# A change to a kernel

A Trainium2 kernel in Tile for eight cores. Each change is traced through the code before it is run; then its result is given, and at the end why.

## The inputs

From the reference program:

~~~python
kernel_name = 'mk_hybrid_d1_jaxref_r4_762c19'
~~~

The reference program's inputs, by name, type and shape, before any split over the cores:

~~~text
L0_attn_a_x: bfloat16 [8, 512, 256]
L0_attn_a_W_in: bfloat16 [256, 1160]
L0_attn_a_W_out: bfloat16 [512, 256]
L0_attn_a_dt_bias: bfloat16 [8]
L0_attn_a_A_log: bfloat16 [8]
L0_attn_a_D_skip: bfloat16 [8]
L0_attn_a_norm_weight: bfloat16 [512]
L0_attn_b_Wq: bfloat16 [256, 256]
L0_attn_b_Wk: bfloat16 [256, 256]
L0_attn_b_Wv: bfloat16 [256, 256]
L0_attn_b_Wb: bfloat16 [256, 8]
L0_attn_b_ln_w: bfloat16 [256]
L0_attn_b_ln_b: bfloat16 [256]
L0_ffn_w1_w: bfloat16 [1024, 256]
L0_ffn_w1_s: bfloat16 [1024]
L0_ffn_w2_w: bfloat16 [1024, 256]
L0_ffn_w2_s: bfloat16 [1024]
L0_ffn_h1_w: bfloat16 [1024, 1024]
L0_ffn_h1_s: bfloat16 [1024]
L0_ffn_h2_w: bfloat16 [1024, 1024]
L0_ffn_h2_s: bfloat16 [1024]
L0_ffn_w3_w: bfloat16 [256, 1024]
L0_ffn_w3_s: bfloat16 [256]
~~~

## The kernel

This version passes the check below.

~~~python
import math
import concourse.bass as bass
from concourse import mybir
BF = mybir.dt.bfloat16
F32 = mybir.dt.float32
ALU = mybir.AluOpType
ACT = mybir.ActivationFunctionType
AX = mybir.AxisListType
CORES = ("core_a", "core_b", "hbm")
GROUPS = [list(range(8))]
def input_shard_spec():
    return {
        "L0_attn_a_x": (CORES, None, None),
        "L0_ffn_w1_w": (CORES, None),
        "L0_ffn_w2_w": (CORES, None),
        "L0_ffn_h1_w": (CORES, None),
        "L0_ffn_h2_w": (CORES, None),
        "L0_ffn_w3_w": (None, CORES),
        "L0_ffn_w1_s": (CORES,),
        "L0_ffn_w2_s": (CORES,),
        "L0_ffn_h1_s": (CORES,),
        "L0_ffn_h2_s": (CORES,),
    }
class K:
    pass
def bc(ap, shape):
    return ap.to_broadcast(shape)
def kernel(tc, ins, outs):
    nc = tc.nc
    with (
        tc.tile_pool(name="const", bufs=1) as cp,
        tc.tile_pool(name="work", bufs=2) as wp,
        tc.tile_pool(name="ps", bufs=1, space=bass.MemoryType.PSUM) as pp,
    ):
        with tc.block(schedule_with_timeline_sim=True):
            _body(tc, nc, ins, outs, cp, wp, pp)
def _body(tc, nc, ins, outs, cp, wp, pp):
    V, S, G, T = nc.vector, nc.scalar, nc.gpsimd, nc.tensor
    I = {k.replace("L0_", ""): v[tuple(slice(None) for _ in v.shape)] for k, v in ins.items()}
    BANKS = {"ffn": 3, "A0": 1, "B0": 1, "A1": 1, "B1": 1, "s": 1}
    def ps(tag, name):
        return pp.tile([128, 512], F32, tag=tag, bufs=BANKS[tag], name=name)
    def tps(tag, name):
        return pp.tile([128, 8, 128], BF, tag=tag, bufs=BANKS[tag], name=name)
    S.preload_act_table_set("natural_log_exp_and_others")
    x_bf = cp.tile([128, 4, 256], BF, name="x_bf")
    xv = I["attn_a_x"].rearrange("b (c p) d -> p (b c) d", p=128)
    for j in range(2):
        nc.sync.dma_start(out=x_bf[:, 2 * j:2 * j + 2], in_=xv[:, 2 * j:2 * j + 2])
    win = cp.tile([128, 2, 1160], BF, name="win")
    winv = I["attn_a_W_in"].rearrange("(k p) n -> p k n", p=128)
    nc.scalar.dma_start(out=win[:, :, 1024:1160], in_=winv[:, :, 1024:1160])
    nc.scalar.dma_start(out=win[:, :, 0:1024], in_=winv[:, :, 0:1024])
    wn = {}
    for nm, cols in (("w1", 256), ("w2", 256), ("h1", 1024), ("h2", 1024)):
        wn[nm] = wp.tile([128, cols], BF, name="n_" + nm, tag="Off") if cols == 1024 else cp.tile([128, cols], BF, name="n_" + nm)
        nc.sync.dma_start(out=wn[nm][:], in_=I["ffn_" + nm + "_w"])
        wn[nm + "s"] = cp.tile([128, 1], BF, name="s_" + nm)
        nc.sync.dma_start(out=wn[nm + "s"][:], in_=I["ffn_" + nm + "_s"].rearrange("(p o) -> p o", o=1))
    wn["w3"] = cp.tile([128, 2, 128], BF, name="n_w3")
    nc.sync.dma_start(out=wn["w3"][:], in_=I["ffn_w3_w"].rearrange("(m p) i -> p m i", p=128))
    wn["w3s"] = cp.tile([128, 2], BF, name="s_w3")
    nc.sync.dma_start(out=wn["w3s"][:], in_=I["ffn_w3_s"].rearrange("(m p) -> p m", p=128))
    alog = cp.tile([128, 8], BF, name="alog")
    nc.scalar.dma_start(out=alog[:], in_=I["attn_a_A_log"].partition_broadcast(128))
    dtb = cp.tile([128, 8], BF, name="dtb")
    nc.scalar.dma_start(out=dtb[:], in_=I["attn_a_dt_bias"].partition_broadcast(128))
    dsk = cp.tile([128, 8], BF, name="dsk")
    nc.sync.dma_start(out=dsk[:], in_=I["attn_a_D_skip"].partition_broadcast(128))
    wout_n = wp.tile([128, 4, 256], BF, name="wout_n", tag="Tb")
    nc.sync.dma_start(out=wout_n[:], in_=I["attn_a_W_out"].rearrange("(k p) n -> p k n", p=128))
    nw = cp.tile([128, 4], BF, name="nw")
    nc.sync.dma_start(out=nw[:], in_=I["attn_a_norm_weight"].rearrange("(k p) -> p k", p=128))
    wqkv = cp.tile([128, 2, 776], BF, name="wqkv")
    for lo, hi, nm in ((0, 256, "Wk"), (256, 264, "Wb"), (264, 520, "Wv"), (520, 776, "Wq")):
        nc.sync.dma_start(out=wqkv[:, :, lo:hi], in_=I["attn_b_" + nm].rearrange("(k p) n -> p k n", p=128))
    lnw = cp.tile([128, 256], BF, name="lnw")
    nc.sync.dma_start(out=lnw[:], in_=I["attn_b_ln_w"].partition_broadcast(128))
    lnb = cp.tile([128, 256], BF, name="lnb")
    nc.sync.dma_start(out=lnb[:], in_=I["attn_b_ln_b"].partition_broadcast(128))
    epsb = cp.tile([128, 1], F32, name="epsb")
    G.memset(epsb[:], 1e-5)
    ident = cp.tile([128, 128], BF, name="ident")
    G.memset(ident[:], 0.0)
    G.affine_select(out=ident[:], in_=ident[:], pattern=[[-1, 128]], compare_op=ALU.not_equal, fill=1.0, base=0, channel_multiplier=1)
    ones32 = cp.tile([128, 128], F32, name="ones32")
    G.memset(ones32[:], 1.0)
    utri = cp.tile([128, 128], F32, name="utri")
    G.affine_select(out=utri[:], in_=ones32[:], pattern=[[1, 128]], compare_op=ALU.is_ge, fill=0.0, base=0, channel_multiplier=-1)
    s3 = cp.tile([96, 32], BF, name="s3")
    G.memset(s3[:], 0.0)
    for m in range(3):
        G.affine_select(out=s3[:], in_=s3[:], pattern=[[-1, 32]], compare_op=ALU.not_equal, fill=1.0, base=-32 * m, channel_multiplier=1)
    freq = cp.tile([128, 16], F32, name="freq")
    for i in range(16):
        V.memset(freq[:, i:i + 1], float(10000.0 ** (-i / 16.0) / (2 * math.pi)))
    hpi = cp.tile([128, 1], F32, name="hpi")
    V.memset(hpi[:], 1.5707960)
    mhalf = cp.tile([128, 16], F32, name="mhalf")
    V.memset(mhalf[:], -0.5)
    maskneg = cp.tile([128, 128], BF, name="maskneg")
    G.memset(maskneg[:], 0.0)
    G.affine_select(out=maskneg[:], in_=maskneg[:], pattern=[[1, 128]], compare_op=ALU.is_ge, fill=-1e30, base=0, channel_multiplier=-1)
    def rstd_of(var_ap, name, stream, scale=1.0):
        t = wp.tile([128, 1], F32, name="ve_" + name, tag="ve_" + stream)
        V.tensor_scalar(out=t[:], in0=var_ap, scalar1=scale, scalar2=1e-5, op0=ALU.mult, op1=ALU.add)
        r = wp.tile([128, 1], F32, name="rs_" + name, tag="rs_" + stream)
        G.tensor_tensor(out=r[:], in0=t[:], in1=mhalf[:, 0:1], op=ALU.pow)
        return r
    def ln_stats(src, name, stream):
        st = wp.tile([128, 6], F32, name="st_" + name, tag="st_" + stream)
        V.bn_stats(out=st[:], in_=src)
        mv = wp.tile([128, 2], F32, name="mv_" + name, tag="mv_" + stream)
        V.bn_aggr(out=mv[:], in_=st[:])
        return mv, rstd_of(mv[:, 1:2], name, stream)
    def norm_T(src, mean, r, name, stream, tag, pool=None):
        xn = wp.tile([128, 256], BF, name="xn_" + name, tag="xn_" + stream)
        V.tensor_scalar(out=xn[:], in0=src, scalar1=mean, scalar2=r, op0=ALU.subtract, op1=ALU.mult)
        p = tps(tag, "trp_" + name)
        for k in range(2):
            T.transpose(p[:, k, :], xn[:, k * 128:(k + 1) * 128], ident[:])
        if pool is not None:
            xT = pool.tile([128, 2, 128], BF, name="xT_" + name)
        else:
            xT = wp.tile([128, 2, 128], BF, name="xT_" + name, tag="xT_" + stream)
        S.copy(out=xT[:], in_=p[:, 0:2, :])
        return xT
    def ln_T(src, name, stream, tag):
        mv, r = ln_stats(src, name, stream)
        return norm_T(src, mv[:, 0:1], r[:], name, stream, tag)
    mva = cp.tile([128, 4, 2], F32, name="mva")
    every = {}
    nblk = {"w1": 2, "w2": 2, "h1": 8, "h2": 8, "w3": 2}
    mine = {n: wp.tile([128, b * 128], BF, name="mine_" + n, tag="NT") if b == 8 else cp.tile([128, b * 128], BF, name="mine_" + n) for n, b in (("w12", 4), ("h1", 8), ("h2", 8), ("w3", 2))}
    for n, b in (("w12", 4), ("h1", 8), ("h2", 8), ("w3", 2)):
        every[n] = cp.tile([128, 8, b * 128], BF, name="ev_" + n)
    sf = {}
    WT = {}
    def scale_w(nm):
        src = wn[nm]
        if nm == "w3":
            for m in range(2):
                V.tensor_scalar_mul(out=src[:, m, :], in0=src[:, m, :], scalar1=sf[nm][:, m:m + 1])
        else:
            V.tensor_scalar_mul(out=src[:], in0=src[:], scalar1=sf[nm][:])
    def tr_w(dst, parts, tag):
        p = tps(tag, "wt_" + dst)
        o = 0
        for nm in parts:
            for j in range(nblk[nm]):
                s_ = wn[nm][:, j, :] if nm == "w3" else wn[nm][:, j * 128:(j + 1) * 128]
                T.transpose(p[:, o, :], s_, ident[:])
                o += 1
        WT[dst] = (p, o)
    def ev_w(dst):
        p, o = WT[dst]
        S.copy(out=mine[dst][:], in_=p[:, 0:o, :].rearrange("p a b -> p (a b)"))
    sz = cp.tile([128, 4, 512], BF, name="sz")
    L = cp.tile([128, 4, 2, 4, 128], BF, name="L")
    for nm in ("w1", "w2", "h1", "h2", "w3"):
        sf[nm] = cp.tile([128, 2 if nm == "w3" else 1], F32, name="sf_" + nm)
        G.tensor_scalar_mul(out=sf[nm][:], in0=wn[nm + "s"][:], scalar1=0.5 if nm == "w2" else 1.0)
    nwf = cp.tile([128, 4], F32, name="nwf")
    G.tensor_copy(out=nwf[:], in_=nw[:])
    wout = cp.tile([128, 4, 256], BF, name="wout")
    dskx = cp.tile([128, 8, 64], BF, name="dskx")
    G.tensor_copy(out=dskx[:], in_=bc(dsk[:].unsqueeze(2), [128, 8, 64]))
    dt = cp.tile([128, 4, 8], F32, name="dt")
    bcs = cp.tile([128, 4, 128], BF, name="bcs")
    rv = cp.tile([128, 4, 2, 2, 16], BF, name="rv")
    rw = cp.tile([128, 4, 2, 2, 16], BF, name="rw")
    cosd = cp.tile([128, 32, 16], BF, name="cosd")
    sind = cp.tile([128, 32, 16], BF, name="sind")
    edec = cp.tile([128, 32], F32, name="edec")
    etot = cp.tile([128, 32], F32, name="etot")
    wdec = cp.tile([128, 32], F32, name="wdec")
    etp = cp.tile([128, 4, 4], F32, name="etp")
    TT = cp.tile([96, 128], BF, name="TT")
    TN = cp.tile([96, 128], BF, name="TN")
    xT = []
    Sst = cp.tile([128, 4, 64], F32, name="Sst")
    Sbd = cp.tile([128, 4, 128], BF, name="Sbd")
    G.memset(Sbd[:], 0.0)
    res = cp.tile([128, 4, 256], F32, name="res")
    last_exp = [None]
    def decay(c, pars=(0, 1)):
        for par in pars:
            lp = ps("ffn", f"lp{c}{par}")
            for hp in range(4):
                q = c * 8 + hp * 2 + par
                T.matmul(lp[:, hp * 128:(hp + 1) * 128], bc(s3[:, q:q + 1], [96, 128]), TN[:], start=(hp == 0), stop=False)
            s3v = s3[:, c * 8:(c + 1) * 8].rearrange("p (a two) -> p a two", two=2)[:, :, par]
            T.matmul(lp[:], TT[:], bc(s3v.unsqueeze(2), [96, 4, 128]), start=False, stop=False)
            T.matmul(lp[:], ident[:], bc(maskneg[:].unsqueeze(1), [128, 4, 128]), start=False, stop=True)
            last_exp[0] = S.activation(out=L[:, c, par].rearrange("p a t -> p (a t)"), in_=lp[:], func=ACT.Exp)
    xs_d, br_d, bT_d = {}, {}, {}
    def mamba_x(c):
        A = f"A{c % 2}"
        xp = ps(A, f"xs{c}")
        for k in range(2):
            T.matmul(xp[:], xT[c][:, k, :], win[:, k, 512:1024], start=(k == 0), stop=(k == 1))
        xdt = wp.tile([128, 8, 64], BF, name=f"xdt{c}", tag="xdt")
        xpv = xp[:].rearrange("p (h n) -> p h n", h=8)
        V.tensor_tensor(out=xdt[:], in0=xpv, in1=bc(dt[:, c, :].unsqueeze(2), [128, 8, 64]), op=ALU.mult)
        xsk = wp.tile([128, 8, 64], BF, name=f"xsk{c}", tag="xsk")
        V.tensor_tensor(out=xsk[:], in0=xpv, in1=dskx[:], op=ALU.mult)
        xs_d[c] = (xdt, xsk)
    def mamba_rot(c, after_first=None):
        br = wp.tile([128, 2, 8, 64], BF, name=f"br{c}", tag="br")
        cc_ = bc(cosd[:, c * 8:(c + 1) * 8].unsqueeze(2), [128, 8, 2, 16])
        ss_ = bc(sind[:, c * 8:(c + 1) * 8].unsqueeze(2), [128, 8, 2, 16])
        t1 = wp.tile([128, 2, 8, 2, 16], BF, name=f"t1{c}", tag="t1")
        t2 = wp.tile([128, 2, 8, 2, 16], BF, name=f"t2{c}", tag="t2")
        for q in range(2):
            (G if c > 1 else V).tensor_tensor(out=t2[:, q], in0=ss_, in1=bc(rw[:, c, q].unsqueeze(1), [128, 8, 2, 16]), op=ALU.mult)
            G.tensor_copy(out=br[:, q, :, 32:64], in_=bc(bcs[:, c, q * 64 + 32:q * 64 + 64].unsqueeze(1), [128, 8, 32]))
        if after_first is not None:
            after_first()
        for q in range(2):
            V.tensor_tensor(out=t1[:, q], in0=cc_, in1=bc(rv[:, c, q].unsqueeze(1), [128, 8, 2, 16]), op=ALU.mult)
            V.tensor_tensor(out=br[:, q, :, 0:32], in0=t1[:, q].rearrange("p h e i -> p h (e i)"), in1=t2[:, q].rearrange("p h e i -> p h (e i)"), op=ALU.add)
        br_d[c] = br
    def mamba_T(c):
        br = br_d[c]
        tp = tps(f"B{c % 2}", f"btp{c}")
        for j in range(8):
            T.transpose(tp[:, j, :], br[:, j // 4, (j % 4) * 2:(j % 4) * 2 + 2, :].rearrange("p h n -> p (h n)"), ident[:])
        bT = wp.tile([128, 2, 4, 128], BF, name=f"bT{c}", tag="bT")
        bT_d[c] = (bT, tp)
    def mamba_bT(c):
        bT, tp = bT_d[c]
        (V.tensor_copy if c == 0 else S.copy)(out=bT[:].rearrange("p q a t -> p (q a) t"), in_=tp[:])
    def mamba_main(c):
        A, B = f"A{c % 2}", f"B{c % 2}"
        xdt, xsk = xs_d[c]
        br, bT = br_d[c], bT_d[c][0]
        M = wp.tile([128, 2, 4, 128], BF, name=f"M{c}", tag="M")
        scp = [ps((A, B)[par], f"sc{c}{par}") for par in range(2)]
        for hp in range(4):
            for par in range(2):
                rows = slice(64 * par, 64 * par + 64)
                T.matmul(scp[par][:, hp * 128:(hp + 1) * 128], bT[rows, 0, hp, :], bT[rows, 1, hp, :], start=True, stop=True)
        for par in range(2):
            V.tensor_tensor(out=M[:, par].rearrange("p a t -> p (a t)"), in0=scp[par][:], in1=L[:, c, par].rearrange("p a t -> p (a t)"), op=ALU.mult)
        if c > 0:
            cd = wp.tile([128, 8, 64], BF, name=f"cd{c}", tag="cd")
            G.tensor_tensor(out=cd[:], in0=br[:, 1], in1=bc(edec[:, c * 8:(c + 1) * 8].unsqueeze(2), [128, 8, 64]), op=ALU.mult)
            tp2 = tps("s", f"cdp{c}")
            for j in range(4):
                T.transpose(tp2[:, j, :], cd[:, 2 * j:2 * j + 2, :].rearrange("p h n -> p (h n)"), ident[:])
            cdT = wp.tile([128, 4, 128], BF, name=f"cdT{c}", tag="cdT")
            S.copy(out=cdT[:], in_=tp2[:, 0:4, :])
        yp = ps(A, f"y{c}")
        T.matmul(yp[:], ident[:], xsk[:].rearrange("p h n -> p (h n)"), start=True, stop=False)
        if c > 0:
            for hp in range(4):
                T.matmul(yp[:, hp * 128:(hp + 1) * 128], cdT[:, hp, :], Sbd[:, hp, :], start=False, stop=False)
        for h in range(8):
            T.matmul(yp[:, h * 64:(h + 1) * 64], M[:, h % 2, h // 2, :], xdt[:, h, :], start=False, stop=(h == 7))
        if c == 0:
            for k in range(4):
                V.tensor_scalar_mul(out=wout[:, k, :], in0=wout_n[:, k, :], scalar1=nwf[:, k:k + 1])
        def state_up():
            xw = wp.tile([128, 8, 64], BF, name=f"xw{c}", tag="xw")
            G.tensor_tensor(out=xw[:], in0=xdt[:], in1=bc(wdec[:, c * 8:(c + 1) * 8].unsqueeze(2), [128, 8, 64]), op=ALU.mult)
            sp_ = ps("s", f"st{c}")
            for hp in range(4):
                T.matmul(sp_[:, hp * 128:(hp + 1) * 128], br[:, 0, 2 * hp:2 * hp + 2, :].rearrange("p h n -> p (h n)"),
                         xw[:, 2 * hp:2 * hp + 2, :].rearrange("p h n -> p (h n)"), start=True, stop=True)
            spv = sp_[:].rearrange("p (a n) -> p a n", a=4)
            if c > 0:
                V.tensor_tensor(out=Sst[:], in0=Sst[:], in1=bc(etp[:, c, :].unsqueeze(2), [128, 4, 64]), op=ALU.mult)
                V.tensor_add(out=Sst[0:64], in0=spv[0:64, :, 0:64], in1=Sst[0:64])
                V.tensor_add(out=Sst[64:128], in0=spv[64:128, :, 64:128], in1=Sst[64:128])
            else:
                V.tensor_copy(out=Sst[0:64], in_=spv[0:64, :, 0:64])
                V.tensor_copy(out=Sst[64:128], in_=spv[64:128, :, 64:128])
            G.tensor_copy(out=Sbd[0:64, :, 0:64], in_=Sst[0:64])
            G.tensor_copy(out=Sbd[64:128, :, 64:128], in_=Sst[64:128])
        if 0 < c < 3:
            state_up()
        g = wp.tile([128, 512], BF, name=f"g{c}", tag="g")
        V.tensor_tensor(out=g[:], in0=yp[:], in1=sz[:, c, :], op=ALU.mult)
        if c == 0:
            state_up()
        g2 = wp.tile([128, 512], BF, name=f"g2{c}", tag="ot")
        ssq = wp.tile([128, 1], F32, name=f"ssq{c}", tag="ssq")
        S.activation(out=g2[:], in_=g[:], func=ACT.Square, accum_out=ssq[:])
        rr = rstd_of(ssq[:], f"rms{c}", "m", scale=1.0 / 512)
        tp3 = tps(B, f"gtp{c}")
        for k in range(4):
            T.transpose(tp3[:, k, :], g[:, k * 128:(k + 1) * 128], ident[:])
        gT = wp.tile([128, 4, 128], BF, name=f"gT{c}", tag="gT")
        S.copy(out=gT[:], in_=tp3[:, 0:4, :])
        op = ps(A, f"op{c}")
        for k in range(4):
            T.matmul(op[:, 0:256], gT[:, k, :], wout[:, k, :], start=(k == 0), stop=(k == 3))
        V.scalar_tensor_tensor(out=res[:, c, :], in0=op[:, 0:256], scalar=rr[:], in1=x_bf[:, c, :], op0=ALU.mult, op1=ALU.add)
    def mamba(c):
        mamba_x(c)
        mamba_rot(c)
        mamba_T(c)
        mamba_bT(c)
        mamba_main(c)
    ET = mybir.EngineType
    with tc.manual_schedule(engines={ET.Activation, ET.PE, ET.DVE}):
        for c in range(4):
            st = wp.tile([128, 6], F32, name=f"st_a{c}", tag="st_a")
            V.bn_stats(out=st[:], in_=x_bf[:, c, :])
            V.bn_aggr(out=mva[:, c, :], in_=st[:])
        lnv = cp.tile([128, 4], F32, name="lnv")
        ra = cp.tile([128, 4], F32, name="ra")
        S.activation(out=lnv[:], in_=mva[:, :, 1], func=ACT.Ln, bias=epsb[:])
        S.activation(out=ra[:], in_=lnv[:], func=ACT.Exp, scale=-0.5)
        xT += [norm_T(x_bf[:, c, :], mva[:, c, 0:1], ra[:, c:c + 1], f"a{c}", "a", "ffn", pool=cp) for c in range(4)]
        av = cp.tile([128, 8], F32, name="av")
        S.activation(out=av[:], in_=alog[:], func=ACT.Exp)
        scale_w("w1")
        scale_w("w2")
        dtu = cp.tile([128, 4, 8], F32, name="dtu")
        bcp = []
        for c in range(4):
            p = ps(("A0", "B0", "A1", "B1")[c], f"bcp{c}")
            bcp.append(p)
            for k in range(2):
                T.matmul(p[:, 0:136], xT[c][:, k, :], win[:, k, 1024:1160], start=(k == 0), stop=(k == 1))
            V.tensor_tensor(out=dtu[:, c, :], in0=p[:, 128:136], in1=dtb[:], op=ALU.add)
        sp = cp.tile([128, 32], F32, name="sp")
        dtu_f = dtu[:].rearrange("p c h -> p (c h)")
        dt_f = dt[:].rearrange("p c h -> p (c h)")
        V.scalar_tensor_tensor(out=sp[:], in0=dtu_f, scalar=-1.0, in1=dtu_f, op0=ALU.mult, op1=ALU.min)
        S.activation(out=sp[:], in_=sp[:], func=ACT.Exp)
        S.activation(out=sp[:], in_=sp[:], func=ACT.Ln, bias=1.0)
        tr_w("w12", ("w1", "w2"), "s")
        zp = {}
        def zmm(c):
            zp[c] = ps("ffn", f"zp{c}")
            for k in range(2):
                T.matmul(zp[c][:], xT[c][:, k, :], win[:, k, 0:512], start=(k == 0), stop=(k == 1))
        scale_w("h1")
        V.scalar_tensor_tensor(out=dt_f, in0=dtu_f, scalar=0.0, in1=sp[:], op0=ALU.max, op1=ALU.add)
        adt = cp.tile([128, 4, 8], F32, name="adt")
        V.tensor_tensor(out=adt[:], in0=dt[:], in1=bc(av[:].unsqueeze(1), [128, 4, 8]), op=ALU.mult)
        dpre = cp.tile([128, 4, 8], F32, name="dpre")
        V.memset(dpre[:, 0, :], 0.0)
        for c in range(1, 4):
            V.tensor_add(out=dpre[:, c, :], in0=dpre[:, c - 1, :], in1=dt[:, c - 1, :])
        mamba_x(0)
        scale_w("h2")
        adt_f = adt[:].rearrange("p c h -> p (c h)")
        ev_w("w12")
        for c in range(4):
            S.copy(out=bcs[:, c, :], in_=bcp[c][:, 0:128])
        cum = ps("s", "cum")
        T.matmul(cum[:, 0:32], utri[:], adt_f, start=True, stop=True)
        T.matmul(cum[:, 64:96], ones32[:], adt_f, start=True, stop=True)
        T.matmul(cum[:, 32:64], utri[:], dt_f, start=True, stop=False)
        T.matmul(cum[:, 32:64], ones32[:], dpre[:].rearrange("p c h -> p (c h)"), start=False, stop=True)
        cums = cp.tile([128, 96], F32, name="cums")
        V.tensor_copy(out=cums[:], in_=cum[:, 0:96])
        tl, th, tt = cums[:, 0:32], cums[:, 32:64], cums[:, 64:96]
        MAGIC = 12582912.0
        ang = wp.tile([128, 32, 16], F32, name="ang", tag="PT")
        rnd = wp.tile([128, 32, 16], F32, name="rnd", tag="PT")
        fs = wp.tile([128, 32, 16], F32, name="fs", tag="A16")
        fc = wp.tile([128, 32, 16], F32, name="fc", tag="A16")
        def rot_s(lo, hi):
            n = hi - lo
            V.tensor_tensor(out=ang[:, lo:hi], in0=bc(th[:, lo:hi].unsqueeze(2), [128, n, 16]), in1=bc(freq[:].unsqueeze(1), [128, n, 16]), op=ALU.mult)
            V.tensor_scalar(out=rnd[:, lo:hi], in0=ang[:, lo:hi], scalar1=MAGIC, scalar2=None, op0=ALU.add)
            V.scalar_tensor_tensor(out=fs[:, lo:hi], in0=rnd[:, lo:hi], scalar=-MAGIC, in1=ang[:, lo:hi], op0=ALU.add, op1=ALU.subtract)
        def rot_c(lo, hi):
            V.tensor_scalar(out=rnd[:, lo:hi], in0=ang[:, lo:hi], scalar1=0.25, scalar2=MAGIC, op0=ALU.add, op1=ALU.add)
            V.scalar_tensor_tensor(out=fc[:, lo:hi], in0=rnd[:, lo:hi], scalar=-MAGIC, in1=ang[:, lo:hi], op0=ALU.add, op1=ALU.subtract)
        def sincos(lo, hi):
            S.activation(out=sind[:, lo:hi], in_=fs[:, lo:hi], func=ACT.Sin, scale=-6.283185)
            S.activation(out=cosd[:, lo:hi], in_=fc[:, lo:hi], func=ACT.Sin, scale=-6.283185, bias=hpi[:])
        wdec_i = cp.tile([128, 32], F32, name="wdec_i")
        S.activation(out=edec[:], in_=tl, func=ACT.Exp, scale=-1.0)
        S.activation(out=etot[:], in_=tt, func=ACT.Exp, scale=-1.0)
        V.tensor_tensor(out=wdec_i[:], in0=tl, in1=tt, op=ALU.subtract)
        S.activation(out=wdec[:], in_=wdec_i[:], func=ACT.Exp)
        tr_w("h1", ("h1",), "A1")
        S.preload_act_table_set("silu_and_others")
        rot_s(0, 8)
        rot_c(0, 8)
        sincos(0, 8)
        zmm(0)
        S.activation(out=sz[:, 0, :], in_=zp[0][:], func=ACT.Silu)
        tsp = cp.tile([128, 96], BF, name="tsp")
        tr1 = cp.tile([128, 32], F32, name="tr1")
        V.tensor_copy(out=tsp[:, 0:32], in_=tl)
        V.tensor_tensor(out=tr1[:], in0=tl, in1=tsp[:, 0:32], op=ALU.subtract)
        V.tensor_copy(out=tsp[:, 32:64], in_=tr1[:])
        V.tensor_tensor(out=tsp[:, 64:96], in0=tr1[:], in1=tsp[:, 32:64], op=ALU.subtract)
        tpp = tps("s", "tpp")
        T.transpose(tpp[:96, 0, :], tsp[:], ident[:])
        ev_w("h1")
        tr_w("h2", ("h2",), "B1")
        ev_w("h2")
        def tn():
            V.tensor_copy(out=TT[:], in_=tpp[:96, 0, :])
            V.tensor_scalar_mul(out=TN[:], in0=tpp[:96, 0, :], scalar1=-1.0)
        bcv = bcs[:].rearrange("p c (q n) -> p (c q) n", q=2)[:, :, 0:32].rearrange("p cq (i e) -> p cq i e", e=2)
        rvf = rv[:].rearrange("p c q e i -> p (c q) e i")
        rwf = rw[:].rearrange("p c q e i -> p (c q) e i")
        G.tensor_copy(out=rvf[:, :, 0, :], in_=bcv[:, :, :, 0])
        G.tensor_copy(out=rvf[:, :, 1, :], in_=bcv[:, :, :, 1])
        G.tensor_copy(out=rwf[:, :, 0, :], in_=bcv[:, :, :, 1])
        G.tensor_scalar_mul(out=rwf[:, :, 1, :], in0=bcv[:, :, :, 0], scalar1=-1.0)
        mamba_rot(0, tn)
        S.preload_act_table_set("natural_log_exp_and_others")
        decay(0, (0,))
        mamba_T(0)
        decay(0, (1,))
        rot_s(8, 32)
        scale_w("w3")
        mamba_bT(0)
        tr_w("w3", ("w3",), "A1")
        ev_w("w3")
        mamba_main(0)
    rot_c(8, 32)
    with tc.issue_after(last_exp[0].ins if hasattr(last_exp[0], "ins") else last_exp[0]), tc.manual_schedule(engines={ET.Activation}):
        S.preload_act_table_set("silu_and_others")
        sincos(8, 32)
        for c in range(1, 4):
            zmm(c)
            S.activation(out=sz[:, c, :], in_=zp[c][:], func=ACT.Silu)
        S.preload_act_table_set("exp_and_others")
        for c in range(1, 4):
            decay(c)
        S.preload_act_table_set("gelu_and_others")
    etv = etot[:].rearrange("p (c a two) -> p c a two", c=4, two=2)
    G.tensor_copy(out=etp[0:64], in_=etv[0:64, :, :, 0])
    G.tensor_copy(out=etp[64:128], in_=etv[64:128, :, :, 1])
    onesb = cp.tile([128, 128], BF, name="onesb")
    G.memset(onesb[:], 1.0)
    negb = cp.tile([128, 128], BF, name="negb")
    G.memset(negb[:], -1.0)
    with tc.collective(replica_groups=GROUPS, shared_outs=[every[n][:] for n in ("w12", "h1", "h2", "w3")], sems=4) as cc:
        for i, n in enumerate(("w12", "h1", "h2", "w3")):
            cc.remote_dma_broadcast_einops(every[n][:], mine[n][:], remote_sem=cc.sems[i], repeat="R p f -> S p R f")
        for i, n in enumerate(("w12", "h1", "h2", "w3")):
            cc.wait_inc(cc.sems[i], 16, acquire=[every[n][:]])
    mP = cp.tile([128, 128], BF, name="mP")
    G.affine_select(out=mP[:], in_=onesb[:], pattern=[[1, 128]], compare_op=ALU.is_ge, fill=0.0, base=0, channel_multiplier=-1)
    G.affine_select(out=mP[:], in_=mP[:], pattern=[[-64, 2], [0, 64]], compare_op=ALU.is_ge, fill=0.0, base=0, channel_multiplier=1)
    blk = cp.tile([128, 128], BF, name="blk")
    G.affine_select(out=blk[:], in_=onesb[:], pattern=[[-16, 8], [0, 16]], compare_op=ALU.is_ge, fill=0.0, base=0, channel_multiplier=1)
    G.affine_select(out=blk[:], in_=blk[:], pattern=[[16, 8], [0, 16]], compare_op=ALU.is_ge, fill=0.0, base=15, channel_multiplier=-1)
    nblk16 = cp.tile([128, 128], BF, name="nblk16")
    G.tensor_scalar_mul(out=nblk16[:], in0=blk[:], scalar1=-1.0)
    mA16 = cp.tile([128, 128], BF, name="mA16")
    G.affine_select(out=mA16[:], in_=nblk16[:], pattern=[[-1, 128]], compare_op=ALU.is_gt, fill=0.0, base=0, channel_multiplier=1)
    mU16 = cp.tile([128, 128], BF, name="mU16")
    G.affine_select(out=mU16[:], in_=nblk16[:], pattern=[[1, 128]], compare_op=ALU.is_gt, fill=0.0, base=0, channel_multiplier=-1)
    mOff = cp.tile([128, 128], BF, name="mOff")
    G.affine_select(out=mOff[:], in_=negb[:], pattern=[[-16, 8], [0, 16]], compare_op=ALU.is_ge, fill=0.0, base=-16, channel_multiplier=1)
    G.affine_select(out=mOff[:], in_=mOff[:], pattern=[[64, 2], [0, 64]], compare_op=ALU.is_ge, fill=0.0, base=63, channel_multiplier=-1)
    bd32 = cp.tile([128, 128], BF, name="bd32")
    G.affine_select(out=bd32[:], in_=onesb[:], pattern=[[-32, 4], [0, 32]], compare_op=ALU.is_ge, fill=0.0, base=0, channel_multiplier=1)
    G.affine_select(out=bd32[:], in_=bd32[:], pattern=[[32, 4], [0, 32]], compare_op=ALU.is_ge, fill=0.0, base=31, channel_multiplier=-1)
    i16 = cp.tile([128, 16], F32, name="i16")
    V.tensor_reduce(out=i16[:], in_=ident[:].rearrange("p (b j) -> p j b", b=8), axis=AX.X, op=ALU.add)
    i16b = cp.tile([128, 8, 16], BF, name="i16b")
    V.tensor_copy(out=i16b[:], in_=bc(i16[:].unsqueeze(1), [128, 8, 16]))
    dexp = cp.tile([128, 8], F32, name="dexp")
    G.memset(dexp[:], 0.5)
    zDS = cp.tile([128, 2, 128], BF, name="zDS")
    G.memset(zDS[:], 0.0)
    e12, eh1, eh2, ew3 = (every[n] for n in ("w12", "h1", "h2", "w3"))
    def hi():
        return tc.high_priority()
    def ffn(c, it, dst, tags=("ffn",), split=1):
        turn = [0]
        def fps(name):
            turn[0] += 1
            return ps(tags[turn[0] % len(tags)], name)
        with hi():
            nT = ln_T(res[:, c, :], f"f{it}{c}", "f", "ffn")
        h1T = wp.tile([128, 8, 128], BF, name=f"h1T{it}{c}", tag="h1T", bufs=3)
        for mg in range(2):
            pa, pb = fps(f"fa{it}{c}{mg}"), fps(f"fb{it}{c}{mg}")
            for w, p in ((0, pa), (1, pb)):
                for m in range(4):
                    for k in range(2):
                        T.matmul(p[:, m * 128:(m + 1) * 128], e12[:, mg * 4 + m, (w * 2 + k) * 128:(w * 2 + k + 1) * 128], nT[:, k, :], start=(k == 0), stop=(k == 1))
            th_ = wp.tile([128, 512], BF, name=f"th{it}{c}{mg}", tag="th")
            u = wp.tile([128, 512], BF, name=f"u{it}{c}{mg}", tag="u")
            with hi():
                S.activation(out=th_[:], in_=pa[:], func=ACT.Tanh, scale=0.5)
                V.scalar_tensor_tensor(out=u[:], in0=th_[:], scalar=1.0, in1=pa[:], op0=ALU.add, op1=ALU.mult)
                V.tensor_tensor(out=h1T[:, mg * 4:mg * 4 + 4, :].rearrange("p m t -> p (m t)"), in0=u[:], in1=pb[:], op=ALU.mult)
        cur = h1T
        for li, ew in enumerate((eh1, eh2)):
            nxt = wp.tile([128, 8, 128], BF, name=f"h{li}{it}{c}", tag=f"hT{li}")
            p = [fps(f"fc{li}{it}{c}{mg}") for mg in range(2)]
            for kh in range(2):
                for mg in range(2):
                    for m in range(4):
                        for k in range(kh * 4, kh * 4 + 4):
                            T.matmul(p[mg][:, m * 128:(m + 1) * 128], ew[:, mg * 4 + m, k * 128:(k + 1) * 128], cur[:, k, :],
                                     start=(m == 0 and k == 0), stop=(m == 3 and k == 7))
            for mg in range(2):
                with hi():
                    S.activation(out=nxt[:, mg * 4:mg * 4 + 4, :].rearrange("p m t -> p (m t)"), in_=p[mg][:], func=ACT.Gelu)
            cur = nxt
        n = 256 // split
        for j in range(split):
            p = fps(f"fd{it}{c}{j}")
            for k in range(8):
                T.matmul(p[:, 0:n], cur[:, k, :], ew3[:, k, j * n:(j + 1) * n], start=(k == 0), stop=(k == 7))
            with hi():
                V.tensor_add(out=dst[j] if split > 1 else dst, in0=p[:, 0:n], in1=res[:, c, j * n:(j + 1) * n])
    DS = cp.tile([128, 2, 128], F32, name="DS")
    state = [None]
    def delta(c):
        A, B = f"A{c % 2}", f"B{c % 2}"
        xT2 = ln_T(res[:, c, :], f"d{c}", "d", A)
        kb = ps(A, f"kb{c}")
        for k in range(2):
            T.matmul(kb[:, 0:264], xT2[:, k, :], wqkv[:, k, 0:264], start=(k == 0), stop=(k == 1))
        qv = ps(B, f"qv{c}")
        for k in range(2):
            T.matmul(qv[:, 256:512], xT2[:, k, :], wqkv[:, k, 264:520], start=(k == 0), stop=(k == 1))
        for g in range(2):
            for k in range(2):
                T.matmul(qv[:, g * 128:(g + 1) * 128], wqkv[:, k, 520 + g * 128:520 + (g + 1) * 128], xT2[:, k, :], start=(k == 0), stop=(k == 1))
        k2 = wp.tile([128, 256], F32, name=f"k2{c}", tag="k2")
        S.activation(out=k2[:], in_=kb[:, 0:256], func=ACT.Square)
        tb = wp.tile([128, 8], F32, name=f"tb{c}", tag="tb")
        S.activation(out=tb[:], in_=kb[:, 256:264], func=ACT.Tanh, scale=0.5)
        sc = wp.tile([128, 16], F32, name=f"sc_{c}", tag="sc_")
        ksq = wp.tile([128, 8], F32, name=f"ksq{c}", tag="ksq")
        V.tensor_reduce(out=ksq[:], in_=k2[:].rearrange("p (h d) -> p h d", h=8), axis=AX.X, op=ALU.add)
        V.tensor_scalar(out=ksq[:], in0=ksq[:], scalar1=1e-24, scalar2=None, op0=ALU.max)
        V.reciprocal(out=ksq[:], in_=ksq[:])
        V.tensor_scalar(out=sc[:, 8:16], in0=tb[:], scalar1=0.125, scalar2=0.125, op0=ALU.mult, op1=ALU.add)
        V.scalar_tensor_tensor(out=sc[:, 0:8], in0=sc[:, 8:16], scalar=4.0, in1=ksq[:], op0=ALU.mult, op1=ALU.mult)
        ex = wp.tile([128, 16], F32, name=f"ex{c}", tag="ex")
        G.tensor_tensor(out=ex[:, 0:8], in0=sc[:, 0:8], in1=dexp[:], op=ALU.pow)
        G.tensor_tensor(out=ex[:, 8:16], in0=sc[:, 8:16], in1=dexp[:], op=ALU.pow)
        rhs = wp.tile([128, 2, 8, 32], BF, name=f"rhs{c}", tag="rhs")
        V.tensor_tensor(out=rhs[:, 1], in0=kb[:, 0:256].rearrange("p (h d) -> p h d", h=8), in1=bc(ex[:, 0:8].unsqueeze(2), [128, 8, 32]), op=ALU.mult)
        kq = wp.tile([128, 2, 2, 128], BF, name=f"kq{c}", tag="kq")
        S.copy(out=kq[:, :, 1, :], in_=qv[:, 0:256].rearrange("p (g t) -> p g t", g=2))
        tv = wp.tile([128, 256], BF, name=f"tv{c}", tag="tv")
        S.activation(out=tv[:], in_=qv[:, 256:512], func=ACT.Tanh, scale=0.5)
        vv = wp.tile([128, 256], BF, name=f"vv{c}", tag="vv")
        V.scalar_tensor_tensor(out=vv[:], in0=tv[:], scalar=1.0, in1=qv[:, 256:512], op0=ALU.add, op1=ALU.mult)
        khat = lambda rows, g: rhs[rows, 1, g * 4:g * 4 + 4, :].rearrange("p h d -> p (h d)")
        allp = slice(0, 128)
        tp = tps(A, f"khp{c}")
        for g in range(2):
            T.transpose(tp[:, g, :], khat(allp, g), ident[:])
        S.copy(out=kq[:, :, 0, :], in_=tp[:, 0:2, :])
        G.tensor_tensor(out=rhs[:, 0], in0=vv[:].rearrange("p (h d) -> p h d", h=8), in1=bc(ex[:, 8:16].unsqueeze(2), [128, 8, 32]), op=ALU.mult)
        PT = wp.tile([128, 8, 128], BF, name=f"PT{c}", tag="PT")
        A16 = wp.tile([128, 8, 128], BF, name=f"A16{c}", tag="A16")
        U16 = wp.tile([128, 8, 128], BF, name=f"U16{c}", tag="bT")
        Off = wp.tile([128, 8, 128], BF, name=f"Off{c}", tag="Off")
        hv = lambda t, r: t[:].rearrange("p (g r) t -> p g r t", g=2)[:, :, r, :]
        mk = lambda m: bc(m[:].unsqueeze(1), [128, 2, 128])
        for r0 in (0, 2):
            gps = {r0: ps(A, f"g{c}{r0}"), r0 + 1: ps(B, f"g{c}{r0 + 1}")}
            for g in range(2):
                for r in (r0, r0 + 1):
                    rows = slice(32 * r, 32 * r + 32)
                    T.matmul(gps[r][:, g * 256:(g + 1) * 256], kq[rows, g, 0, :], kq[rows, g].rearrange("p w t -> p (w t)"), start=True, stop=True,
                             tile_position=(32 * r, 0))
            for r in (r0, r0 + 1):
                gv = gps[r][:].rearrange("p (g w t) -> p g w t", g=2, w=2)
                gs = wp.tile([128, 2, 128], BF, name=f"gs{c}{r}", tag="gs", bufs=4)
                S.copy(out=gs[:], in_=gv[:, :, 0, :])
                V.tensor_tensor(out=hv(A16, r), in0=gs[:], in1=mk(mA16), op=ALU.mult)
                V.tensor_tensor(out=hv(U16, r), in0=gs[:], in1=mk(mU16), op=ALU.mult)
                V.tensor_tensor(out=hv(PT, r), in0=gv[:, :, 1, :], in1=mk(mP), op=ALU.mult)
                G.tensor_tensor(out=hv(Off, r), in0=gs[:], in1=mk(mOff), op=ALU.mult)
        def jac(lhsT, R, base, name, tag):
            p = ps(tag, f"jac{c}_{name}")
            for h in range(8):
                T.matmul(p[:, h * 16:(h + 1) * 16], lhsT[:, h, :], R[:, h, :], start=True, stop=True)
            Rn = wp.tile([128, 8, 16], BF, name=f"R{c}_{name}", tag=f"jR{c % 2}", bufs=4)
            V.tensor_tensor(out=Rn[:].rearrange("p h j -> p (h j)"), in0=p[:, 0:128], in1=base[:].rearrange("p h j -> p (h j)"), op=ALU.add)
            return Rn
        A2 = wp.tile([128, 8, 128], BF, name=f"A2{c}", tag="M")
        for hh in range(2):
            ap_ = ps((A, B)[hh], f"ap{c}{hh}")
            for h in range(4):
                T.matmul(ap_[:, h * 128:(h + 1) * 128], U16[:, hh * 4 + h, :], A16[:, hh * 4 + h, :], start=True, stop=True)
            S.copy(out=A2[:, hh * 4:hh * 4 + 4, :].rearrange("p h t -> p (h t)"), in_=ap_[:])
        Rb = jac(A16, i16b, i16b, "b", A)
        R = Rb
        for it in range(7):
            R = jac(A2, R, Rb, it, B)
        Tb = wp.tile([128, 8, 8, 16], BF, name=f"Tb{c}", tag="Tb")
        blkv = blk[:].rearrange("p (b j) -> p b j", b=8)
        for h in range(8):
            eng = V if h % 2 else G
            eng.tensor_tensor(out=Tb[:, h], in0=bc(R[:, h, :].unsqueeze(1), [128, 8, 16]), in1=blkv, op=ALU.mult)
        Tv = lambda h: Tb[:, h].rearrange("p b j -> p (b j)")
        NT = wp.tile([128, 8, 128], BF, name=f"NT{c}", tag="NT")
        for hh in range(2):
            np_ = ps((A, B)[hh], f"np{c}{hh}")
            for h in range(4):
                T.matmul(np_[:, h * 128:(h + 1) * 128], Off[:, hh * 4 + h, :], Tv(hh * 4 + h), start=True, stop=True)
            S.copy(out=NT[:, hh * 4:hh * 4 + 4, :].rearrange("p h t -> p (h t)"), in_=np_[:])
        hview = lambda p: p.rearrange("p (w h d) -> p w h d", w=2, h=4)
        r0p = ps(A, f"r0p{c}")
        for h in range(8):
            T.matmul(hview(r0p[:, (h // 4) * 256:(h // 4) * 256 + 256])[:, :, h % 4, :], Tv(h), rhs[:, :, h, :], start=True, stop=True)
        R0 = wp.tile([128, 512], BF, name=f"R0{c}", tag="R0")
        S.copy(out=R0[:], in_=r0p[:])
        U = [hview(R0[:, 0:256]), hview(R0[:, 256:512])]
        for it in range(3):
            for hh in range(2):
                p = ps((A, B)[hh], f"hor{c}_{it}{hh}")
                for h in range(4):
                    T.matmul(hview(p[:, 0:256])[:, :, h, :], NT[:, hh * 4 + h, :], U[hh][:, :, h, :], start=True, stop=True)
                Un = wp.tile([128, 256], BF, name=f"U{c}_{it}{hh}", tag=f"U{hh}{c % 2}", bufs=3)
                V.tensor_tensor(out=Un[:], in0=p[:, 0:256], in1=R0[:, hh * 256:hh * 256 + 256], op=ALU.add)
                U[hh] = hview(Un[:])
        tp4 = tps("s", f"wtp{c}")
        for g in range(2):
            T.transpose(tp4[:, g, :], U[g][:, 1].rearrange("p h d -> p (h d)"), ident[:])
        wT = wp.tile([128, 2, 128], BF, name=f"wT{c}", tag="wT")
        S.copy(out=wT[:], in_=tp4[:, 0:2, :])
        Uh = wp.tile([128, 8, 32], BF, name=f"Uh{c}", tag="Uh")
        DSin = []
        for s in range(2):
            P = slice(64 * s, 64 * s + 64)
            prev = state[0]
            DSin.append(prev if prev is not None else zDS)
            if prev is not None:
                up = ps("s", f"up{c}{s}")
                for g in range(2):
                    T.matmul(up[:, g * 128:(g + 1) * 128], wT[:, g, :], prev[:, g, :], start=True, stop=True)
                for hh in range(2):
                    V.tensor_tensor(out=Uh[P, hh * 4:hh * 4 + 4], in0=U[hh][P, 0], in1=up[P, hh * 128:(hh + 1) * 128].rearrange("p (h d) -> p h d", h=4), op=ALU.subtract)
            else:
                for hh in range(2):
                    G.tensor_copy(out=Uh[P, hh * 4:hh * 4 + 4], in_=U[hh][P, 0])
            if c < 3 or s == 0:
                du = ps("s", f"du{c}{s}")
                for g in range(2):
                    T.matmul(du[:, g * 128:(g + 1) * 128], khat(P, g), Uh[P, g * 4:g * 4 + 4, :].rearrange("p h d -> p (h d)"), start=True, stop=True)
                duv = du[:, 0:256].rearrange("p (g v) -> p g v", g=2)
                if prev is None:
                    V.tensor_copy(out=DS[:], in_=duv)
                else:
                    V.tensor_add(out=DS[:], in0=duv, in1=DS[:])
                DSb = wp.tile([128, 2, 128], BF, name=f"DSb{c}{s}", tag="DSb", bufs=4)
                V.tensor_tensor(out=DSb[:], in0=DS[:], in1=bc(bd32[:].unsqueeze(1), [128, 2, 128]), op=ALU.mult)
                state[0] = DSb
        op = ps("s", f"do{c}")
        for s in range(2):
            P = slice(64 * s, 64 * s + 64)
            for g in range(2):
                T.matmul(op[P, g * 128:(g + 1) * 128], kq[:, g, 1, P], DSin[s][:, g, :], start=(g == 0), stop=False)
        for h in range(8):
            T.matmul(op[:, h * 32:(h + 1) * 32], PT[:, h, :], Uh[:, h, :], start=False, stop=(h == 7))
        mv, r = ln_stats(op[:, 0:256], f"o{c}", "o")
        t = wp.tile([128, 256], F32, name=f"ot{c}", tag="ot")
        V.tensor_scalar(out=t[:], in0=op[:, 0:256], scalar1=mv[:, 0:1], scalar2=r[:], op0=ALU.subtract, op1=ALU.mult)
        V.tensor_tensor(out=t[:], in0=t[:], in1=lnw[:], op=ALU.mult)
        G.tensor_tensor(out=res[:, c, :], in0=res[:, c, :], in1=lnb[:], op=ALU.add)
        V.tensor_tensor(out=res[:, c, :], in0=res[:, c, :], in1=t[:], op=ALU.add)
    outv = outs[0].rearrange("b (c p) d -> c p b d", p=128)
    def final(c):
        nsp = 2 if c == 3 else 1
        n = 256 // nsp
        fin = [wp.tile([128, n], BF, name=f"fin{c}{j}", tag=f"fin{n}{j}") for j in range(nsp)]
        ev = [wp.tile([128, 8, n], BF, name=f"evo{c}{j}", tag=f"evo{n}{j}", bufs=2 if nsp == 1 else 1) for j in range(nsp)]
        if nsp == 1:
            ffn(c, 1, fin[0][:])
        else:
            ffn(c, 1, [f[:] for f in fin], tags=("ffn", "A0", "ffn", "B0", "ffn", "A1", "B1"), split=nsp)
        with tc.collective(replica_groups=GROUPS, shared_outs=[e[:] for e in ev], sems=nsp) as cc:
            for j in range(nsp):
                cc.remote_dma_broadcast_einops(ev[j][:], fin[j][:], remote_sem=cc.sems[j], repeat="R p f -> S p R f")
            for j in range(nsp):
                cc.wait_inc(cc.sems[j], 16, acquire=[ev[j][:]])
        for j in range(nsp):
            nc.sync.dma_start(out=outv[c][:, :, j * n:(j + 1) * n], in_=ev[j][:])
    for c in range(1, 4):
        mamba(c)
    for c in range(4):
        ffn(c, 0, res[:, c, :])
        delta(c)
    for c in range(4):
        final(c)
~~~

## The check

Each version is built for the chip and then run in the instruction-level simulator with its race detector on. The run must end, and the outputs must be finite and agree with the reference within bounds. A version can fail by a data race, a semaphore race, a deadlock, NaN or inf, wrong values, a read of memory that it has not written, or a refusal by the build. The simulator fills memory that was never written with NaN and refuses most reads of bytes that still belong to an earlier tile. Tile gives a tile its slot at its first write; tiles of one tag take their slots in the order in which the code first writes them, while other ready work may be reordered; a deadlock over slots is found when the kernel is built.

## Change 1, to the kernel above

~~~diff
--- before.py
+++ after.py
@@ -42,6 +42,8 @@
         return pp.tile([128, 512], F32, tag=tag, bufs=BANKS[tag], name=name)
     def tps(tag, name):
         return pp.tile([128, 8, 128], BF, tag=tag, bufs=BANKS[tag], name=name)
+    wsrc = wp.tile([128, 2, 128], BF, name="wsrc", tag="gs", bufs=4)
+    V.memset(wsrc[:], 0.0)
     S.preload_act_table_set("natural_log_exp_and_others")
     x_bf = cp.tile([128, 4, 256], BF, name="x_bf")
     xv = I["attn_a_x"].rearrange("b (c p) d -> p (b c) d", p=128)
@@ -163,6 +165,7 @@
     nwf = cp.tile([128, 4], F32, name="nwf")
     G.tensor_copy(out=nwf[:], in_=nw[:])
     wout = cp.tile([128, 4, 256], BF, name="wout")
+    G.tensor_tensor(out=wout[:], in0=wout_n[:], in1=bc(nwf[:].unsqueeze(2), [128, 4, 256]), op=ALU.mult)
     dskx = cp.tile([128, 8, 64], BF, name="dskx")
     G.tensor_copy(out=dskx[:], in_=bc(dsk[:].unsqueeze(2), [128, 8, 64]))
     dt = cp.tile([128, 4, 8], F32, name="dt")
@@ -257,9 +260,6 @@
                 T.matmul(yp[:, hp * 128:(hp + 1) * 128], cdT[:, hp, :], Sbd[:, hp, :], start=False, stop=False)
         for h in range(8):
             T.matmul(yp[:, h * 64:(h + 1) * 64], M[:, h % 2, h // 2, :], xdt[:, h, :], start=False, stop=(h == 7))
-        if c == 0:
-            for k in range(4):
-                V.tensor_scalar_mul(out=wout[:, k, :], in0=wout_n[:, k, :], scalar1=nwf[:, k:k + 1])
         def state_up():
             xw = wp.tile([128, 8, 64], BF, name=f"xw{c}", tag="xw")
             G.tensor_tensor(out=xw[:], in0=xdt[:], in1=bc(wdec[:, c * 8:(c + 1) * 8].unsqueeze(2), [128, 8, 64]), op=ALU.mult)
@@ -302,8 +302,15 @@
         mamba_T(c)
         mamba_bT(c)
         mamba_main(c)
+    nwarm = [0]
+    def warm(n):
+        p = ps("s", f"warm{nwarm[0]}")
+        nwarm[0] += 1
+        for i in range(n):
+            T.matmul(p[:], wsrc[:, 0, :], bc(wsrc[:, 1:2, :], [128, 4, 128]), start=True, stop=True)
     ET = mybir.EngineType
     with tc.manual_schedule(engines={ET.Activation, ET.PE, ET.DVE}):
+        warm(12)
         for c in range(4):
             st = wp.tile([128, 6], F32, name=f"st_a{c}", tag="st_a")
             V.bn_stats(out=st[:], in_=x_bf[:, c, :])
@@ -315,8 +322,6 @@
         xT += [norm_T(x_bf[:, c, :], mva[:, c, 0:1], ra[:, c:c + 1], f"a{c}", "a", "ffn", pool=cp) for c in range(4)]
         av = cp.tile([128, 8], F32, name="av")
         S.activation(out=av[:], in_=alog[:], func=ACT.Exp)
-        scale_w("w1")
-        scale_w("w2")
         dtu = cp.tile([128, 4, 8], F32, name="dtu")
         bcp = []
         for c in range(4):
@@ -325,6 +330,8 @@
             for k in range(2):
                 T.matmul(p[:, 0:136], xT[c][:, k, :], win[:, k, 1024:1160], start=(k == 0), stop=(k == 1))
             V.tensor_tensor(out=dtu[:, c, :], in0=p[:, 128:136], in1=dtb[:], op=ALU.add)
+        scale_w("w1")
+        scale_w("w2")
         sp = cp.tile([128, 32], F32, name="sp")
         dtu_f = dtu[:].rearrange("p c h -> p (c h)")
         dt_f = dt[:].rearrange("p c h -> p (c h)")
@@ -345,8 +352,6 @@
         V.memset(dpre[:, 0, :], 0.0)
         for c in range(1, 4):
             V.tensor_add(out=dpre[:, c, :], in0=dpre[:, c - 1, :], in1=dt[:, c - 1, :])
-        mamba_x(0)
-        scale_w("h2")
         adt_f = adt[:].rearrange("p c h -> p (c h)")
         ev_w("w12")
         for c in range(4):
@@ -357,6 +362,7 @@
         T.matmul(cum[:, 32:64], utri[:], dt_f, start=True, stop=False)
         T.matmul(cum[:, 32:64], ones32[:], dpre[:].rearrange("p c h -> p (c h)"), start=False, stop=True)
         cums = cp.tile([128, 96], F32, name="cums")
+        scale_w("h2")
         V.tensor_copy(out=cums[:], in_=cum[:, 0:96])
         tl, th, tt = cums[:, 0:32], cums[:, 32:64], cums[:, 64:96]
         MAGIC = 12582912.0
@@ -372,32 +378,38 @@
         def rot_c(lo, hi):
             V.tensor_scalar(out=rnd[:, lo:hi], in0=ang[:, lo:hi], scalar1=0.25, scalar2=MAGIC, op0=ALU.add, op1=ALU.add)
             V.scalar_tensor_tensor(out=fc[:, lo:hi], in0=rnd[:, lo:hi], scalar=-MAGIC, in1=ang[:, lo:hi], op0=ALU.add, op1=ALU.subtract)
+        def rot_rest():
+            n = 24
+            thr = bc(th[:, 8:32].unsqueeze(2), [128, n, 16])
+            fr = bc(freq[:].unsqueeze(1), [128, n, 16])
+            G.tensor_tensor(out=ang[:, 8:32], in0=thr, in1=fr, op=ALU.mult)
+        def rot_rest2():
+            V.tensor_scalar(out=rnd[:, 8:32], in0=ang[:, 8:32], scalar1=MAGIC, scalar2=None, op0=ALU.add)
+            V.scalar_tensor_tensor(out=fs[:, 8:32], in0=rnd[:, 8:32], scalar=-MAGIC, in1=ang[:, 8:32], op0=ALU.add, op1=ALU.subtract)
+            rot_c(8, 32)
         def sincos(lo, hi):
             S.activation(out=sind[:, lo:hi], in_=fs[:, lo:hi], func=ACT.Sin, scale=-6.283185)
             S.activation(out=cosd[:, lo:hi], in_=fc[:, lo:hi], func=ACT.Sin, scale=-6.283185, bias=hpi[:])
         wdec_i = cp.tile([128, 32], F32, name="wdec_i")
-        S.activation(out=edec[:], in_=tl, func=ACT.Exp, scale=-1.0)
-        S.activation(out=etot[:], in_=tt, func=ACT.Exp, scale=-1.0)
-        V.tensor_tensor(out=wdec_i[:], in0=tl, in1=tt, op=ALU.subtract)
-        S.activation(out=wdec[:], in_=wdec_i[:], func=ACT.Exp)
         tr_w("h1", ("h1",), "A1")
         S.preload_act_table_set("silu_and_others")
+        ev_w("h1")
         rot_s(0, 8)
         rot_c(0, 8)
+        rot_rest()
         sincos(0, 8)
-        zmm(0)
-        S.activation(out=sz[:, 0, :], in_=zp[0][:], func=ACT.Silu)
         tsp = cp.tile([128, 96], BF, name="tsp")
         tr1 = cp.tile([128, 32], F32, name="tr1")
         V.tensor_copy(out=tsp[:, 0:32], in_=tl)
         V.tensor_tensor(out=tr1[:], in0=tl, in1=tsp[:, 0:32], op=ALU.subtract)
         V.tensor_copy(out=tsp[:, 32:64], in_=tr1[:])
         V.tensor_tensor(out=tsp[:, 64:96], in0=tr1[:], in1=tsp[:, 32:64], op=ALU.subtract)
+        zmm(0)
+        S.activation(out=sz[:, 0, :], in_=zp[0][:], func=ACT.Silu)
+        tr_w("h2", ("h2",), "B1")
+        ev_w("h2")
         tpp = tps("s", "tpp")
         T.transpose(tpp[:96, 0, :], tsp[:], ident[:])
-        ev_w("h1")
-        tr_w("h2", ("h2",), "B1")
-        ev_w("h2")
         def tn():
             V.tensor_copy(out=TT[:], in_=tpp[:96, 0, :])
             V.tensor_scalar_mul(out=TN[:], in0=tpp[:96, 0, :], scalar1=-1.0)
@@ -409,24 +421,26 @@
         G.tensor_copy(out=rwf[:, :, 0, :], in_=bcv[:, :, :, 1])
         G.tensor_scalar_mul(out=rwf[:, :, 1, :], in0=bcv[:, :, :, 0], scalar1=-1.0)
         mamba_rot(0, tn)
-        S.preload_act_table_set("natural_log_exp_and_others")
+        rot_rest2()
+        for c in range(1, 4):
+            zmm(c)
+            S.activation(out=sz[:, c, :], in_=zp[c][:], func=ACT.Silu)
+        sincos(8, 32)
+        S.preload_act_table_set("exp_and_others")
         decay(0, (0,))
+        V.tensor_tensor(out=wdec_i[:], in0=tl, in1=tt, op=ALU.subtract)
         mamba_T(0)
+        mamba_x(0)
         decay(0, (1,))
-        rot_s(8, 32)
+        S.activation(out=wdec[:], in_=wdec_i[:], func=ACT.Exp)
+        S.activation(out=edec[:], in_=tl, func=ACT.Exp, scale=-1.0)
+        S.activation(out=etot[:], in_=tt, func=ACT.Exp, scale=-1.0)
         scale_w("w3")
         mamba_bT(0)
         tr_w("w3", ("w3",), "A1")
         ev_w("w3")
         mamba_main(0)
-    rot_c(8, 32)
     with tc.issue_after(last_exp[0].ins if hasattr(last_exp[0], "ins") else last_exp[0]), tc.manual_schedule(engines={ET.Activation}):
-        S.preload_act_table_set("silu_and_others")
-        sincos(8, 32)
-        for c in range(1, 4):
-            zmm(c)
-            S.activation(out=sz[:, c, :], in_=zp[c][:], func=ACT.Silu)
-        S.preload_act_table_set("exp_and_others")
         for c in range(1, 4):
             decay(c)
         S.preload_act_table_set("gelu_and_others")
~~~

### Trace

**Step 1. Hunks in order.**
- `wsrc`: new bf16 [128, 2, 128] tile in tag "gs" (bufs 4), zeroed by VectorE.
- `wout`: four VectorE multiplies inside `mamba_main(0)` become one GpSimd multiply by broadcast `nwf`.
- `warm`: 12 matmuls into one PSUM tile of tag "s", first on the manual PE order.
- `scale_w("w1")`, `scale_w("w2")` go after the `dtu` adds; `scale_w("h2")` goes just before the `cums` copy; `mamba_x(0)` goes after `mamba_T(0)` (bank A0).
- `rot_rest` (GpSimd) and `rot_rest2` (VectorE) replace `rot_s(8, 32)` and the later `rot_c(8, 32)`.
- `edec`, `etot`, `wdec` and `wdec_i` move after the first decay.
- `ev_w("h1")`, `zmm(0)`, `tr_w("h2")`, `ev_w("h2")` and `tpp` are reordered; `zmm(1..3)`, their Silu and `sincos(8, 32)` enter the first manual block; table preloads change.

**Step 2. `wsrc` and its slot.** Is it written before it is read? `V.memset(wsrc[:], 0.0)` covers both halves; `warm` reads `wsrc[:, 0, :]` and `wsrc[:, 1:2, :]`. The later `gs` tiles have the same shape and dtype, so the slot size does not grow. With four slots, `wsrc` takes one; the fourth `gs` tile can use a remaining slot and the later ones follow releases. The last reader of `wsrc` is the twelfth warm matmul, which waits only for the memset and bank "s". No cycle arises.

**Step 3. Warm matmul legality.** The stationary operand is [128, 128] bf16; the moving operand is broadcast to [128, 4, 128], which is 512 columns; the output is `p[:]`, 512 fp32, exactly one 2 KiB bank. The Trainium skill's PSUM page sets that limit at 512 fp32. Each matmul has `start=True`, so each overwrites. Nobody reads the tile, so stale accumulation cannot leak. The next users of "s" are transposes of `w12`, which overwrite, and `cum`, treated in step 5.

**Step 4. `wout` on GpSimd.** Operands: `wout_n` bf16 [128, 4, 256] in SBUF, `nwf` fp32 broadcast on the last axis, output SBUF. No PSUM is touched, which matters because GpSimd cannot access it. Who writes `nwf`? `G.tensor_copy(out=nwf[:], in_=nw[:])` stands on the line above the `wout` allocation. All 4 × 256 columns are written, and index k of `nwf` scales block k, as the removed loop did. The reader `T.matmul(op[:, 0:256], gT[:, k, :], wout[:, k, :], ...)` is traced later in every chunk, so a dependency exists. `wout_n` is the first tile of "Tb" and is released after this one read.

**Step 5. Bank "s" order.** First writes: `warm0`, `wt_w12`, `cum`, `tpp`, `st0`.
- `wt_w12` waits for warm (same engine) and for `scale_w("w1")`, `scale_w("w2")`, now after four `dtu` adds on VectorE. Those need `bcp0..3`, earlier on PE.
- `cum` waits for `ev_w("w12")`, on ScalarE after both `sp` activations; these need only VectorE's `sp` line, which stands before.
- `cum[:, 0:32]` and `[64:96]` are complete groups; then `[32:64]` opens with `start=True` and closes with the next matmul. Clearing bits of the bank does not erase the finished columns.
- `tpp` waits for the `cums` copy and `tsp`, both ahead of `tn` on VectorE.
- `st0` waits for `tn`'s two reads of `tpp`.
The chain is acyclic.

**Step 6. Banks A0, B0, A1, B1.** A0: `bcp0`, `xs0`, `sc00`, `y0`, `op0`. Does moving `mamba_x(0)` late block anything? `bcp0` is released by the `bcs` copy, long before. `xdt` and `xsk` on VectorE follow `wdec_i` and wait for `xs0`; PE reaches `xs0` after `lp00` and `btp0`. `lp00` needs `TN`, earlier on VectorE; `btp0` needs `br`, written earlier in the code by VectorE and GpSimd. B0: `bcp1`, `btp0`, `sc01`, `gtp0`; `mamba_bT(0)` frees it before `M`. A1: `bcp2`, `wt_h1`, `wt_w3`; `ev_w("h1")` frees it. B1: `bcp3`, `wt_h2`. `wt_h2` needs `scale_w("h2")`, which stands before the `cums` copy. This closes.

**Step 7. Tag "ffn", three banks.** Sequence: four `trp_a`, `zp0`, `zp1`, `zp2`, `zp3`, `lp00`, `lp01`. `zp3` reuses `zp0`'s bank after `sz` 0; `lp00` needs `sz` 1 done; `lp01` needs `sz` 2. ScalarE runs `sz` 1, 2, 3, then `sincos(8, 32)`, then the decay Exp. Could `sincos(8, 32)` wait on something behind the decay? It waits for `rot_rest2`, which on VectorE follows `mamba_rot(0, tn)` and precedes `wdec_i` and `xdt`. `mamba_rot(0)` needs `sincos(0, 8)`, already issued. No cycle.

**Step 8. `ang` halves.** `rot_s(0, 8)` writes `ang[:, 0:8]` on VectorE; `rot_rest` writes `ang[:, 8:32]` on GpSimd from `th[:, 8:32]`, that is `cums` columns 40 to 63, in SBUF. Shapes are [128, 24, 16] on all three operands. `rot_rest2` reads `ang[:, 8:32]` after the GpSimd write in code, so Tile places a semaphore. `rnd[:, 8:32]` is consumed into `fs` before `rot_c(8, 32)` rewrites it; `fc` uses the new one. The formula equals the removed `rot_s`. `sind` and `cosd` columns 8 to 31 are filled before `mamba_rot(1)`.

**Step 9. Decay factors.** `wdec` is first read in `state_up` of chunk 0, `edec` in chunk 1, `etot` by the `etp` copies; all stand later in the code. `wdec_i` is written on VectorE before its Exp.

**Step 10. Tables.** Silu and Sin run under "silu_and_others", the pairing the removed block also had; Exp follows "exp_and_others", an Exp set by the ScalarE page. No Ln remains after the switch, since `rstd_of` uses `ALU.pow`. The question is the order of the three moved Exps, which follow `last_exp`, against the "gelu_and_others" preload in the second manual block. That block hangs on `last_exp`, not on `etot`. Interleaving would leave data dependencies intact; the build places a load before every activation that needs one, so a worse order costs time.

**Step 11. Weighing.** No step ended in a fault. The riskiest new access is the GpSimd write of `ang[:, 8:32]` beside VectorE's use of the same tile; `G.tensor_tensor(out=ang[:, 8:32], ...)` preceding `rot_rest2()` in code closes it. Residual risk lies in slot order across the three manually ordered engines, traced acyclic in steps 5 to 7. The forecast is a pass.

Verdict before the run: it passes the check (chance of passing: 86 in 100).

### Result

The version passed the check.

## Why change 1 passed

A near version read memory that it had not written, or went out of bounds:

~~~text
concourse.bass_interp.WorkerFailure: Worker process crashed during simulation: 1 (exit code 1), 2 (exit code 1), 3 (exit code 1), 4 (exit code 1), 5 (exit code 1), 6 (exit code 1), 7 (exit code 1), 8 (exit code 1)
Worker 1 raised RuntimeError: Attempt to read data for sbuf tensor fs_356 (id: 92) accessed memory that's uninitialized
(The other workers' errors are in this exception's `raised`, and on stderr.)
~~~

From that version to this one:

~~~diff
--- before.py
+++ after.py
@@ -414,8 +414,4 @@
             V.tensor_copy(out=TT[:], in_=tpp[:96, 0, :])
             V.tensor_scalar_mul(out=TN[:], in0=tpp[:96, 0, :], scalar1=-1.0)
-        for c in range(1, 4):
-            zmm(c)
-            S.activation(out=sz[:, c, :], in_=zp[c][:], func=ACT.Silu)
-        sincos(8, 32)
         bcv = bcs[:].rearrange("p c (q n) -> p (c q) n", q=2)[:, :, 0:32].rearrange("p cq (i e) -> p cq i e", e=2)
         rvf = rv[:].rearrange("p c q e i -> p (c q) e i")
@@ -427,4 +423,8 @@
         mamba_rot(0, tn)
         rot_rest2()
+        for c in range(1, 4):
+            zmm(c)
+            S.activation(out=sz[:, c, :], in_=zp[c][:], func=ACT.Silu)
+        sincos(8, 32)
         S.preload_act_table_set("exp_and_others")
         decay(0, (0,))
~~~

The place that could most easily have broken is the first read of columns 8 to 31 of `fs` and `fc`. `rot_s(0, 8)` and `rot_c(0, 8)` fill only columns 0 to 7. The other 24 now come from `rot_rest2()`, which writes `fs[:, 8:32]` and calls `rot_c(8, 32)`. `sincos(8, 32)` stands after that call, so the Sin activations read written bytes and depend on those VectorE writes.

The near version differs only in having the `zmm`/Silu loop and `sincos(8, 32)` ahead of `mamba_rot(0, tn)` and `rot_rest2()`. There the ScalarE read precedes its producer in the code, so no read-after-write dependency exists to hold it. The message names `fs_356` as uninitialized. It names no instruction, but only the `sind` activation in `sincos` reads `fs`, and `sincos(0, 8)` stands after `rot_s(0, 8)`, so the read is the one in `sincos(8, 32)`.

The rule: Tile's traced dependencies put a read behind a write only if the write stands earlier in the code, and an activation like these must not read unwritten memory. The first half follows from how dependencies are traced, the second from the check and the message. In the kernel before this change, `rot_s(8, 32)` and `rot_c(8, 32)` both stood ahead of `sincos(8, 32)`.

The trace in hindsight. The forecast was right. Step 7 decided it: `sincos(8, 32)` "waits for `rot_rest2`", though it asked this only as a deadlock question. Step 8 has `fs` and `fc` written by `rot_rest2` but never checks that the calls stand in that order, and step 11 ranks `ang[:, 8:32]` as the riskiest access instead.

Step 2 is false unless its count includes `wsrc` itself: "the fourth `gs` tile can use a remaining slot". Four slots less one for `wsrc` leave three, so the fourth `gs` tile after it needs a released slot; `wsrc`'s is free once the 12 warm matmuls end.

The result settles, in the build and the simulator, the slot and bank order of steps 5 to 7. What happens on a chip was not run.

To carry over. When a computation is split so that a consumer's columns come from a new helper, check column by column that the helper's call stands in the code before the consumer's call, not merely that the helper is defined.
